# A change to a kernel

A Trainium2 kernel in raw Bass. Each change is traced through the code before it is run; then its result is given, and at the end why.

## The inputs

The reference program's inputs, by name, type and shape:

~~~text
x: float32 [2048, 256]
adj: int32 [2048, 2048]
L0_gnn_x2: float32 [2048, 256]
L0_gnn_v: float32 [2048, 256]
L1_gnn_in_W: float32 [256, 256]
L1_gnn_in_b: float32 [256]
L1_gnn_out_W: float32 [256, 256]
L1_gnn_out_b: float32 [256]
L1_gnn_r_W: float32 [256, 768]
L1_gnn_r_b: float32 [256]
L1_gnn_z_W: float32 [256, 768]
L1_gnn_z_b: float32 [256]
L1_gnn_h_W: float32 [256, 768]
L1_gnn_h_b: float32 [256]
L1_gnn_o1_W: float32 [256, 256]
L1_gnn_o1_b: float32 [256]
L1_gnn_o2_W: float32 [256, 256]
L1_gnn_o2_b: float32 [256]
L2_gnn_W_self: float32 [256, 256]
L2_gnn_b_self: float32 [256]
L2_gnn_W_nb: float32 [256, 256]
L2_gnn_b_nb: float32 [256]
L2_gnn_W_comb: float32 [512, 256]
L2_gnn_b_comb: float32 [256]
L3_gnn_WQ: float32 [256, 256]
L3_gnn_WK: float32 [256, 256]
L3_gnn_WV: float32 [256, 256]
L3_gnn_we: float32 [1, 32]
L3_gnn_be: float32 [1]
~~~

## The kernel

This version passes the check below. Parts that the changes do not touch are left out, as marked.

~~~python
from contextlib import ExitStack
import concourse.bass as bass
from concourse import mybir
ALU = mybir.AluOpType
ACT = mybir.ActivationFunctionType
F32 = mybir.dt.float32
F16 = mybir.dt.float16
BF16 = mybir.dt.bfloat16
I32 = mybir.dt.int32
AX_X = mybir.AxisListType.X
P = 128
N = 2048
D = 256
H = 8
HD = D // H
NT = N // P
DC = D // P
CW = 512
NC = N // CW
# ... lines 20 to 24 left out
def split_halves(nc, eng, hi, lo, src, scale, hi_done):
    nc.vector.tensor_scalar(hi, src, scale, None, ALU.mult).then_inc(hi_done[0], 1)
    hi_done[1] += 1
    eng.wait_ge(hi_done[0], hi_done[1])
    return nc.vector.scalar_tensor_tensor(lo, src, scale, hi, ALU.mult, ALU.subtract)
HG = P // HD
def stack_head(queue, h, stack, hi, lo, order, done):
    fc, r = divmod(h, HG)
    for g, half in enumerate(order):
        queue.dma_start(stack[g * HD:(g + 1) * HD, h, :],
                        (hi, lo)[half][r * HD:(r + 1) * HD, fc, :]).then_inc(done, 16)
    return 16 * len(order)
# ... lines 37 to 43 stand in the diff
    LAST = PAIRS - 1
    TW = 1024 if hard else 512
    TC = N // TW
    SC = 2
    SW = N // SC
    NB = 4
    CREDIT = 2 * SC * H
    BANKS = [0, 1] if hard else [0, 1, 2, 0, 1, 2, 0, 2]
    EARLY = 2 if hard else 3
    OB = 2 if hard else 1
    low = -2.0 ** 60 if hard else -BIG
    PT = F16 if hard else F32
    with ExitStack() as ctx:
        def sb(n, shape, dt):
            return ctx.enter_context(nc.sbuf_tensor(name + n, shape, dt))
        def sem(n):
            return ctx.enter_context(nc.semaphore(name + n))
        mask = sb("mask", [P, 2, N], F32)
        S = sb("S", [P, NB, N], F32)
        pt_hi = sb("pt_hi", [P, 2, N], F16)
        pt_lo = None if hard else sb("pt_lo", [P, 2, N], F16)
        mn = sb("mn", [P, NB, SC], F32)
        sums = sb("sums", [P, 2, H], F32)
        rinv = sb("rinv", [P, 2, H], F32)
# ... lines 68 to 74 stand in the diff
        adj_landed = [sem(f"adj_landed{b}") for b in range(2)]
        adj_used = sem("adj_used")
        scores_ready = sem("scores_ready")
        masked = sem("masked")
        probs_ready = sem("probs_ready")
        transposed = sem("transposed")
# ... lines 81 to 92 stand in the diff
        x_landed = sem("x_landed") if x_rows is not None else None
        beside_landed = sem("beside_landed") if beside else None
        passed_dve = sem("passed_dve")
        passed_pool = sem("passed_pool")
# ... lines 97 to 100 left out
        def bank(b, c):
            n = (TC * b + c) % len(BANKS)
            back = next(d for d in range(1, len(BANKS) + 1) if BANKS[(n - d) % len(BANKS)] == BANKS[n])
            return BANKS[n], back
        def bank_free(pe, i, j, c):
            u, b = spot(i, j)[:2]
            back = bank(b, c)[1]
            if hard:
                pe.wait_ge(half_read[c], u + 1)
                return
            units, user = divmod(c - back, TC)
            if user == TC - 1:
                pe.wait_ge(last_used, 2 + u + units + 1)
            else:
                pe.wait_ge(banks_used, (TC - 1) * (2 + u + units) + user + 1)
# ... lines 116 to 129 left out
        def _(sp):
            if stacks:
                for h in range(1, H):
                    for stack in stacks:
                        stack_head(sp, h, *stack, stack_landed[h - 1])
            if x_rows is not None:
                for landed in stack_landed:
                    sp.wait_ge(landed, 16 * 4 * len(stacks))
                sp.dma_start(X[:], x_rows).then_inc(x_landed, 16)
                for dst, src in beside:
                    sp.dma_start(dst, src).then_inc(beside_landed, 16)
            with sp.Fori(1, PAIRS) as i:
                for b in range(2):
                    sp.wait_ge(adj_used, 2 * i + b - 1)
                    sp.dma_start(adj_in[:, b, :],
                                 adj_tiles[bass.ds(2 * i + b, 1)].rearrange("o p n -> (o p) n")
                                 ).then_inc(adj_landed[b], 16)
            if beside:
# ... lines 148 to 157 stand in the diff
                        pool.wait_ge(adj_landed[b], 16 * i)
                    pool.wait_ge(masked, CREDIT + SC * H * (2 * i + b - 1))
                    pool.sem_inc(passed_pool, 1)
                    nc.gpsimd.tensor_scalar(mask[:, b, :], adj_in[:, b, :], 0.0, low, ALU.is_le, ALU.mult
                                            ).then_inc(unbiased, 1)
                    pool.wait_ge(unbiased, 2 * i + b + 1)
                    pool.sem_inc(passed_pool, 1)
                    nc.gpsimd.tensor_scalar(mask[:, b, :], mask[:, b, :], score_bias, None, ALU.add
                                            ).then_inc(adj_used, 1)
                pool.wait_ge(first_mask, 1)
                pool.sem_inc(adj_used, 1)
                make_mask(0, 1)
                with pool.Fori(1, PAIRS) as i:
                    for b in range(2):
                        make_mask(i, b)
# ... lines 173 to 181 stand in the diff
                    u, b, h, q = spot(i, j)
                    at = (j // H + 1) % 2
                    cols = slice(h * MW, (h + 1) * MW)
                    if h == 0:
# ... lines 186 to 190 left out
                        pool.sem_inc(passed_pool, 1)
                    part = nc.gpsimd.tensor_scalar(mask[:, at, cols], adj_in[:, at, cols], 0.0, low, ALU.is_le,
                                                   ALU.mult)
                    if h == PARTS - 1:
# ... lines 195 to 201 stand in the diff
                pool.wait_ge(first_mask, 1)
                pool.sem_inc(adj_used, 1)
                pair(0, False)
# ... lines 205 to 208 left out
        def _(pe):
            def scores(i, j, chunks):
                u, b, h, q = spot(i, j)
                if stacks and 0 < j < H and chunks[0] == 0 and (not isinstance(i, int) or i == 0):
                    pe.wait_ge(stack_landed[h - 1], 16 * 4 * len(stacks))
                for c in chunks:
                    pe.wait_ge(masked, CREDIT - SC + SC * u + c + 1)
                    for k in range(SW // CW):
                        col = c * SW + k * CW
                        last = nc.tensor.matmul(ps_S[:, c, k * CW:(k + 1) * CW],
                                                qs[:, h, bass.ds(q * P, P)] if not isinstance(q, int)
                                                else qs[:, h, q * P:(q + 1) * P],
                                                ks[:, h, col:col + CW], start=True, stop=True)
                    last.then_inc(scores_ready, 1)
            def flip(i, j, c):
                u, b, h, q = spot(i, j)
                src = hot[:, b % NB, :] if hard else S[:, b % NB, :]
                at, back = bank(b, c)
                pe.wait_ge(probs_ready, (NB if hard else 0) + u + 1)
                bank_free(pe, i, j, c)
                for k in range(TW // P):
                    last = nc.tensor.transpose(ps_T[:, at, k * P:(k + 1) * P],
                                               src[:, c * TW + k * P:c * TW + (k + 1) * P], ident[:])
                last.then_inc(transposed, 1)
            def weigh(i, j):
                u, b, h, q = spot(i, j)
                if hard:
                    for c in range(TC):
                        pe.wait_ge(half_read[c], u + 2)
                else:
                    pe.wait_ge(banks_used, (TC - 1) * (2 + u + 1))
# ... lines 240 to 242 left out
                halves = [pt_hi] if hard else [pt_hi, pt_lo]
                for t in range(NT):
                    for half in halves:
                        last = nc.tensor.matmul(ps_O[:, (j // H) % OB, h, :], half[:, b % 2, t * P:(t + 1) * P],
                                                vs[:, t, h, :], start=(t == 0 and half is pt_hi),
                                                stop=(t == NT - 1 and half is halves[-1]))
                last.then_inc(pv_done, 1)
            def slot(i, j):
# ... lines 251 to 257 left out
                if valid(i, j):
                    for c in range(EARLY, TC):
                        flip(i, j, c)
                if valid(i, j + 3):
                    scores(i, j + 3, [0])
# ... lines 263 to 269 stand in the diff
            run(pe, prologue, slot)
        @block.scalar
        def _(act):
            def exponent(i, j):
                u, b, h, q = spot(i, j)
                at = b % NB
                act.wait_ge(masked, CREDIT + SC * (u + 1))
                if hard:
                    act.wait_ge(transposed, TC * (u + 1))
                    nc.scalar.activation(hot[:, at, :], S[:, at, :], ACT.Exp, bias=mn[:, at, 1:2],
# ... lines 280 to 283 left out
            def high(i, j, c):
                u, b, h, q = spot(i, j)
                act.wait_ge(transposed, NB * TC + TC * u + c + 1)
                if c == 0:
                    act.wait_ge(pv_done, u + 1)
                nc.scalar.activation(pt_hi[:, b % 2, c * TW:(c + 1) * TW], ps_T[:, bank(b, c)[0], :], ACT.Copy
                                     ).then_inc(half_read[c] if hard else hi_ready, 1)
            def copy_last(i, j):
                u, b, h, q = spot(i, j)
                act.wait_ge(pool_low, u + 1)
                nc.scalar.activation(pt_full[:, b % 2, :], ps_T[:, bank(b, TC - 1)[0], :], ACT.Copy
                                     ).then_inc(last_used, 1)
            def low_out(i, j):
                u, b, h, q = spot(i, j)
                act.wait_ge(pv_done, 2 + u + 1)
                nc.scalar.activation(o_low[:, (j // H) % 2, :, :], ps_O[:, (j // H) % OB, :, HD:2 * HD], ACT.Copy
                                     ).then_inc(olow_ready, 1)
            def slot(i, j):
                if not hard and valid(i, j):
                    for c in range(TC - 1):
                        high(i, j, c)
# ... lines 305 to 312 stand in the diff
            def prologue():
                if hard:
                    act.sem_inc(half_read[0], 1)
                    act.sem_inc(probs_ready, NB)
                else:
                    act.sem_inc(last_used, 2)
# ... lines 319 to 321 left out
        def _(dve):
            def mask_chunk(i, j, c):
# ... lines 324 to 326 left out
                if c == 0:
                    if hard:
                        dve.wait_ge(probs_ready, u + 1)
                    else:
                        dve.wait_ge(transposed, TC * (u + 1))
# ... lines 332 to 334 left out
                dve.sem_inc(passed_dve, 1)
                cols = slice(c * SW, (c + 1) * SW)
                nc.vector.tensor_tensor_reduce(S[:, b % NB, cols], ps_S[:, c, :], mask[:, (j // H) % 2, cols], -scale,
                                               mn[:, b % NB, 0:1] if c else -scale * low / 2 if hard else 3.0e38,
                                               ALU.add, ALU.min, accum_out=mn[:, b % NB, c:c + 1]).then_inc(masked, 1)
            def take_half(i, j):
                u, b, h, q = spot(i, j)
                dve.wait_ge(transposed, NB * TC + TC * (u + 1))
                dve.wait_ge(pv_done, u + 1)
                nc.vector.tensor_copy(pt_hi[:, b % 2, TW:2 * TW], ps_T[:, bank(b, 1)[0], :]).then_inc(half_read[1], 1)
# ... lines 345 to 351 stand in the diff
                u, b, h, q = spot(i, j)
                at = (j // H) % 2
                dve.wait_ge(olow_ready, q + 1)
                nc.vector.tensor_tensor(o_sum[:, at], ps_O[:, (j // H) % OB, :, 0:HD], o_low[:, at], ALU.add
                                        ).then_inc(o_used, 1)
                if not hard:
                    nc.vector.reciprocal(rinv[:, at, :], sums[:, at, :]).then_inc(tail, 1)
            def normalise(i, j):
# ... lines 360 to 363 left out
                nc.vector.tensor_tensor(o_sum[:, at], o_sum[:, at],
                                        rinv[:, at, :].rearrange("p (h o) -> p h o", o=1).broadcast_to([P, H, HD]),
                                        ALU.mult).then_inc(tail, 1)
            def add_to_x(i, j):
                u, b, h, q = spot(i, j)
                at = (j // H) % 2
                if hard:
# ... lines 371 to 373 left out
                if x_rows is not None:
                    dve.wait_ge(x_landed, 16)
                xq = X[:, q, :] if isinstance(q, int) else X[:, bass.ds(q, 1), :].rearrange("p o d -> p (o d)")
                nc.vector.scalar_tensor_tensor(xq, o_sum[:, at].rearrange("p h d -> p (h d)"), out_scale, xq,
                                               ALU.mult, ALU.add)
            def slot(i, j):
# ... lines 380 to 384 left out
                if not hard and valid(i, j):
                    low_half(i, j, 0)
                    low_half(i, j, 1)
                if hard and valid(i, j):
                    take_half(i, j)
                if ending and not hard:
# ... lines 391 to 393 left out
                if not hard and valid(i, j):
# ... lines 395 to 397 left out
            def prologue():
                dve.sem_inc(masked, CREDIT)
                if hard:
                    dve.sem_inc(half_read[1], 1)
                else:
                    dve.sem_inc(banks_used, 2 * (TC - 1))
                dve.sem_inc(o_used, OB)
                first = nc.vector.tensor_scalar(mask[:, 0, :], adj_in[:, 0, :], 0.0, low, ALU.is_le, ALU.mult)
                if hard:
                    first.then_inc(unbiased, 1)
                    dve.wait_ge(unbiased, 1)
                    first = nc.vector.tensor_scalar(mask[:, 0, :], mask[:, 0, :], score_bias, None, ALU.add)
                first.then_inc(first_mask, 1)
                dve.wait_ge(first_mask, 1)
                for j in range(2):
# ... lines 413 to 419 stand in the diff
        def sb(n, shape, dt):
            return ctx.enter_context(nc.sbuf_tensor(name + n, shape, dt))
        def sem(n):
            return ctx.enter_context(nc.semaphore(name + n))
# ... lines 424 to 428 left out
        if update is not None:
            jobs, func, bias, YT = update
            ps_y = ctx.enter_context(nc.psum_tensor(name + "ps_y", [P, 4, CW], F32))
            ps_back = ctx.enter_context(nc.psum_tensor(name + "ps_back", [P, 2, 2, D], F32))
# ... lines 433 to 442 left out
        if XT is not None:
            ps = ctx.enter_context(nc.psum_tensor(name + "ps", [P, 2, CW], F32))
            flipped = sem("flipped")
            read = sem("read")
# ... lines 447 to 464 stand in the diff
                for n in range(2 * c, 2 * c + 2):
                    pe.wait_ge(y_ready, DC * (c + 1))
                    if n >= 2:
                        pe.wait_ge(x_updated, n - 1)
                    for k in range(2):
                        t = 2 * n + k
                        for fc in range(DC):
                            last = nc.tensor.transpose(ps_back[:, n % 2, k, fc * P:(fc + 1) * P],
                                                       YT[:, fc, t * P:(t + 1) * P], ident[:])
                    last.then_inc(y_back, 1)
            if update is not None:
                for c in range(NC):
                    for oc in range(DC):
# ... lines 478 to 480 left out
                        for k, (W, src) in enumerate(jobs):
                            for kc in range(DC):
                                last = nc.tensor.matmul(ps_y[:, n % 4, :], W[:, kc, oc * P:(oc + 1) * P],
                                                        src[:, kc, c * CW:(c + 1) * CW], start=(k == 0 and kc == 0),
# ... lines 485 to 489 left out
            if beside is not None:
                beside.products(pe)
            if XT is not None:
                for n, (fc, c) in enumerate(groups):
# ... lines 494 to 496 left out
                    for k in range(CW // P):
                        last = nc.tensor.transpose(ps[:, n % 2, k * P:(k + 1) * P],
                                                   X[:, c * (CW // P) + k, fc * P:(fc + 1) * P], ident[:])
                    last.then_inc(flipped, 1)
        @block.scalar
        def _(act):
            if update is not None:
                for n in range(NC * DC):
                    c, oc = divmod(n, DC)
                    act.wait_ge(y_made, n + 1)
                    nc.scalar.activation(YT[:, oc, c * CW:(c + 1) * CW], ps_y[:, n % 4, :], func,
                                         bias=bias[:, oc:oc + 1], scale=1.0).then_inc(y_ready, 1)
            if beside is not None:
                beside.copy_biases(act)
# ... lines 511 to 513 left out
            if beside is not None:
                beside.copies(act)
            if XT is not None:
                for n, (fc, c) in enumerate(groups):
                    act.wait_ge(flipped, n + 1)
                    nc.scalar.activation(XT[:, fc, c * CW:(c + 1) * CW], ps[:, n % 2, :], ACT.Copy
                                         ).then_inc(read, 1)
        @block.vector
        def _(dve):
            nc.vector.memset(eps[:], EPS).then_inc(eps_done, 1)
            if beside is not None:
                beside.bias_columns(dve)
# ... lines 526 to 529 left out
            for n in range(NT // 2):
                pair = slice(2 * n, 2 * n + 2)
                if update is not None:
                    dve.wait_ge(y_back, n + 1)
                    nc.vector.tensor_tensor(X[:, pair, :], ps_back[:, n % 2], X[:, pair, :], ALU.add
                                            ).then_inc(x_updated, 1)
                    dve.wait_ge(x_updated, n + 1)
                for t in range(2 * n, 2 * n + 2):
                    nc.vector.bn_stats(stats[:, t, :], X[:, t, :]).then_inc(stats_done, 1)
# ... lines 539 to 544 left out
            for t in range(NT):
                nc.vector.tensor_scalar(X[:, t, :], X[:, t, :], mean_var[:, t, 0:1], rstd[:, t:t + 1],
                                        ALU.subtract, ALU.mult).then_inc(normed, 1)
            if halves is not None:
                dve.wait_ge(normed, NT)
                nc.vector.tensor_scalar(halves[:, :, 0, :], X[:, :, :], STATE_SCALE, None, ALU.mult
                                        ).then_inc(hi_done, 1)
                dve.wait_ge(hi_done, 1)
                nc.vector.scalar_tensor_tensor(halves[:, :, 1, :], X[:, :, :], STATE_SCALE, halves[:, :, 0, :],
                                               ALU.mult, ALU.subtract)
            if beside is not None:
                beside.degree_parts(dve)
def gated_loads(ins, G, bload, gate_bias):
    loads = [(bload[:, s, :], ins[f"L1_gnn_{n}_b"]) for s, n in enumerate(("in", "out"))]
    for g, n in enumerate("rzh"):
        loads.append((G[:, :, g, :], ins[n + "WT"].rearrange("(c p) f -> p c f", p=P)))
        loads.append((gate_bias[:, g, :], ins[f"L1_gnn_{n}_b"]))
    return loads
class GatedWeights:
    EACH = GATES * D // 2
    def __init__(self, nc, ctx, ins, G, bload, cparts, sel):
        def sb(n, shape, dt):
            return ctx.enter_context(nc.sbuf_tensor("gw_" + n, shape, dt))
        def sem(n):
            return ctx.enter_context(nc.semaphore("gw_" + n))
        self.nc, self.ins, self.bload, self.cparts, self.sel = nc, ins, bload, cparts, sel
        self.Gflat = G[:].rearrange("p c g f -> p c (g f)")
        self.W = [sb("W0", [P, DC, D], F32), sb("W1", [P, DC, D], F32)]
        self.bcol = sb("bcol", [P, 2, DC, 6], F32)
        self.c_all = sb("c_all", [6, GATES * D], F32)
        self.piece = sb("piece", [6, 3, GATES * D], BF16)
        self.ps = ctx.enter_context(nc.psum_tensor("gw_ps", [P, 2, 2, CW], F32))
        self.psc = ctx.enter_context(nc.psum_tensor("gw_psc", [6, 2, CW], F32))
        self.landed = sem("landed")
# ... lines 579 to 584 left out
    def load(self, sp):
        for s, n in enumerate(("in", "out")):
            sp.dma_start(self.W[s][:], self.ins[f"L1_gnn_{n}_W"].rearrange("(c p) f -> p c f", p=P)
                         ).then_inc(self.landed, 16)
    def products(self, pe):
# ... lines 590 to 598 left out
        pe.wait_ge(self.landed, 16 * 2)
        for n in range(2 * DC):
# ... lines 601 to 603 left out
            for half in range(2):
                for kc in range(DC):
                    last = nc.tensor.matmul(self.ps[:, n % 2, half, 0:EACH], self.W[s][:, kc, fc * P:(fc + 1) * P],
# ... lines 607 to 609 left out
    def copy_biases(self, act):
        act.wait_ge(self.cmade, 1)
        for dst in (self.c_all[:], self.piece[:, 0, :]):
            self.nc.scalar.activation(dst.rearrange("p (a e) -> p a e", a=2), self.psc[:, :, 0:self.EACH], ACT.Copy
# ... lines 614 to 619 left out
    def link(self, dve, ins):
        ins.then_inc(self.chain, 1)
        self.count += 1
        dve.wait_ge(self.chain, self.count)
    def bias_columns(self, dve):
        nc = self.nc
        self.link(dve, nc.vector.memset(self.bcol[:], 0.0))
        for s in range(2):
            b = self.bload[:, s, :].rearrange("p (c o) -> p c o", o=1).broadcast_to([P, DC, 3])
            ins = nc.vector.tensor_copy(self.bcol[:, s, :, 3 * s:3 * s + 3], b)
        self.link(dve, ins)
# ... lines 631 to 640 left out
def soft_inputs(nc, xT, x2T, v, adj, adj_in, ks_stack, qs_stack, vs, in_scale):
    with ExitStack() as ctx:
        def sb(n, shape, dt):
            return ctx.enter_context(nc.sbuf_tensor("si_" + n, shape, dt))
        def sem(n):
            return ctx.enter_context(nc.semaphore("si_" + n))
        raw = [sb(f"raw{n}", [P, DC, N], F32) for n in range(2)]
        raw_v = sb("raw_v", [P, NT * H, HD], F32)
        landed = [[sem(f"landed{n}_{fc}") for fc in range(DC)] for n in range(2)]
# ... lines 650 to 655 left out
        stacks = (ks_stack, qs_stack)
        @block.sync
        def _(sp):
            for fc in range(DC):
                for n, src in enumerate((x2T, xT)):
                    sp.dma_start(raw[n][:, fc, :], src[fc * P:(fc + 1) * P, :]).then_inc(landed[n][fc], 16)
# ... lines 662 to 667 left out
            for b in range(2):
                sp.dma_start(adj_in[:, b, :], adj[b * P:(b + 1) * P, :]).then_inc(adj_landed, 16)
# ... lines 670 to 672 left out
        def _(dve):
            for fc in range(DC):
                for n, (stack, hi, lo, order) in enumerate(stacks):
                    dve.wait_ge(landed[n][fc], 16)
# ... lines 677 to 681 left out
def build_adjacency(nc, adj, stage, A, AT, halves, kept, deg_rows, ident16):
# ... lines 683 to 685 left out
    with ExitStack() as ctx:
# ... lines 687 to 691 left out
        landed = [ctx.enter_context(nc.semaphore(f"ba_landed{b}")) for b in range(2)]
# ... lines 693 to 701 left out
        def _(sp):
            for t in range(NT):
                if t >= 2:
                    sp.wait_ge(cast, t - 1)
                sp.dma_start(stage[:, t % 2, :], adj_tiles[t]).then_inc(landed[t % 2], 16)
        @block.scalar
        def _(act):
            for t in range(NT):
                act.wait_ge(landed[t % 2], 16 * (t // 2 + 1))
# ... lines 711 to 762 left out
def gated_steps(nc, A, AT, ST, halves, G, cparts, deg_rows, gate_bias, ident, work, kept):
    with ExitStack() as ctx:
        def sb(n, shape, dt):
            return ctx.enter_context(nc.sbuf_tensor("gs_" + n, shape, dt))
        def sem(n):
            return ctx.enter_context(nc.semaphore("gs_" + n))
# ... lines 769 to 790 left out
        TB = NT // 2
        TC = TB // NC
# ... lines 793 to 810 left out
        def _(pe):
            pe.sem_inc(gate_read, 2)
            pe.sem_inc(gate_ready, 1)
# ... lines 814 to 823 left out
            def chunk(s, c, n, first, last_chunk):
# ... lines 825 to 827 left out
                for m in range(MB):
                    if summed_before(s, c, m) is not None:
                        continue
                    src, fc = (AT, A)[m // DC], m % DC
# ... lines 832 to 841 left out
                for g in range(GATES):
# ... lines 843 to 845 left out
                    for oc in range(DC):
                        k = g * DC + oc
                        pe.wait_ge(gate_read, GB * n + k + 1)
                        pe.sem_inc(passed_pe, 1)
# ... lines 850 to 853 left out
                        if g < 2:
                            for kc in range(DC):
                                nc.tensor.matmul(out, G[:, 2 * DC + kc, g, cols], ST[:, kc, columns(c)],
                                                 start=False, stop=False)
                        for m in range(MB):
                            pe.wait_ge(msg_ready, 1 + MB * n + m + 1)
                            last = nc.tensor.matmul(out, G[:, m, g, cols], msg[:, m, :], start=False,
                                                    stop=(g < 2 and m == MB - 1))
                        if g == 2:
                            pe.wait_ge(rs_ready, DC * (n + 1))
                            for kc in range(DC):
                                last = nc.tensor.matmul(out, G[:, 2 * DC + kc, g, cols], r[:, kc, :],
# ... lines 866 to 869 left out
        def _(act):
            act.sem_inc(msg_ready, 1)
            def high(s, banks, late):
                for x, b in enumerate(banks):
                    act.wait_ge(flipped, turn(s, late, x) + 1)
                    nc.scalar.activation(halves[:, 2 * b:2 * b + 2, 0, :],
                                         ps_T[:, b % 2, :].rearrange("p (k f) -> p k f", k=2), ACT.Copy,
                                         scale=STATE_SCALE).then_inc(hi_done, 1)
            def chunk(s, c, n, first, last_chunk):
                if first:
                    high(s, LATE, True)
                for m in range(MB):
# ... lines 882 to 884 left out
                    else:
                        act.sem_inc(summed, 1)
# ... lines 887 to 891 left out
                for g, (out, func) in enumerate(((r, ACT.Sigmoid), (z, ACT.Sigmoid), (cand, ACT.Tanh))):
                    if last_chunk and g == GATES - 1:
                        high(s, EARLY, False)
# ... lines 895 to 901 left out
        def _(dve):
            dve.sem_inc(delta, 1)
            dve.sem_inc(lo_done, 2)
            def low_half(s, banks, late):
                for x, b in enumerate(banks):
                    dve.wait_ge(hi_done, turn(s, late, x) + 1)
                    nc.vector.scalar_tensor_tensor(halves[:, 2 * b:2 * b + 2, 1, :],
                                                   ps_T[:, b % 2, :].rearrange("p (k f) -> p k f", k=2), STATE_SCALE,
                                                   halves[:, 2 * b:2 * b + 2, 0, :], ALU.mult, ALU.subtract
                                                   ).then_inc(lo_done, 1)
            def chunk(s, c, n, first, last_chunk):
                if first:
                    low_half(s, LATE, True)
                st = ST[:, :, columns(c)]
                for oc in range(DC):
                    dve.wait_ge(gate_read, 2 + GB * n + oc + 1)
                    nc.vector.tensor_tensor(r[:, oc, :], r[:, oc, :], ST[:, oc, columns(c)], ALU.mult
# ... lines 919 to 928 left out
def feature_matmul(nc, name, YT, jobs, funcs, beside=()):
    func, bias = funcs
    with ExitStack() as ctx:
        ps = ctx.enter_context(nc.psum_tensor(name + "ps", [P, 4, CW], F32))
        made = ctx.enter_context(nc.semaphore(name + "made"))
        read = ctx.enter_context(nc.semaphore(name + "read"))
        if beside:
            loaded = ctx.enter_context(nc.semaphore(name + "loaded"))
        block = ctx.enter_context(nc.Block())
        banks = [(c, oc) for c in range(NC) for oc in range(DC)]
        if beside:
            @block.sync
            def _(sp):
                for dst, src in beside:
                    sp.dma_start(dst, src).then_inc(loaded, 16)
                sp.wait_ge(loaded, 16 * len(beside))
        @block.tensor
        def _(pe):
            for n, (c, oc) in enumerate(banks):
                if n >= 4:
                    pe.wait_ge(read, n - 3)
                for k, (W, XT) in enumerate(jobs):
                    for kc in range(DC):
                        last = nc.tensor.matmul(ps[:, n % 4, :], W[:, kc, oc * P:(oc + 1) * P],
                                                XT[:, kc, c * CW:(c + 1) * CW], start=(k == 0 and kc == 0),
                                                stop=(k == len(jobs) - 1 and kc == DC - 1))
                last.then_inc(made, 1)
        @block.scalar
        def _(act):
            for n, (c, oc) in enumerate(banks):
                act.wait_ge(made, n + 1)
                nc.scalar.activation(YT[:, oc, c * CW:(c + 1) * CW], ps[:, n % 4, :], func,
                                     bias=bias[:, oc:oc + 1], scale=1.0).then_inc(read, 1)
class MeanWeights:
    def __init__(self, nc, ctx, srcs, Wx, Wa, bias):
        def sb(n, shape, dt):
            return ctx.enter_context(nc.sbuf_tensor("mw_" + n, shape, dt))
        self.nc, self.srcs, self.Wx, self.Wa, self.bias = nc, srcs, Wx, Wa, bias
        self.WT = [sb("WT0", [P, DC, D], F32), sb("WT1", [P, DC, D], F32)]
        self.C = sb("C", [P, 2 * DC, D], F32)
        self.b = sb("b", [P, 2, DC], F32)
        self.bc = sb("bc", [P, DC], F32)
        self.ps = ctx.enter_context(nc.psum_tensor("mw_ps", [P, 2, DC, D], F32))
        self.psb = ctx.enter_context(nc.psum_tensor("mw_psb", [P, DC], F32))
        self.landed = ctx.enter_context(nc.semaphore("mw_landed"))
        self.made = ctx.enter_context(nc.semaphore("mw_made"))
    def load(self, sp):
        W_selfT, b_self, W_nbT, b_nb, W_comb, b_comb = self.srcs
        for s, (w, bb) in enumerate(((W_selfT, b_self), (W_nbT, b_nb))):
            sp.dma_start(self.WT[s][:], w.rearrange("(c p) f -> p c f", p=P)).then_inc(self.landed, 16)
            sp.dma_start(self.b[:, s, :], bb).then_inc(self.landed, 16)
        sp.dma_start(self.C[:], W_comb.rearrange("(c p) f -> p c f", p=P)).then_inc(self.landed, 16)
        sp.dma_start(self.bc[:], b_comb).then_inc(self.landed, 16)
    def products(self, pe):
        nc, C = self.nc, self.C
        pe.wait_ge(self.landed, 16 * 6)
# ... lines 985 to 996 left out
    def copies(self, dve):
        nc = self.nc
        dve.wait_ge(self.made, 1)
        nc.vector.tensor_copy(self.Wx[:], self.ps[:, 0])
        nc.vector.tensor_copy(self.Wa[:], self.ps[:, 1])
        dve.wait_ge(self.landed, 16 * 6)
        nc.vector.tensor_tensor(self.bias[:], self.psb[:], self.bc[:], ALU.add)
def mean_neighbours(nc, AT, halves, agg, deg_rows, ones16, weights):
    with ExitStack() as ctx:
# ... lines 1006 to 1019 left out
        def _(pe):
            for c in range(NC):
# ... lines 1022 to 1028 left out
                for fc in range(DC):
                    for t in range(NT):
                        for half in range(2):
                            last = nc.tensor.matmul(ps[:, c % 2, fc, :], halves[:, t, half, fc * P:(fc + 1) * P],
# ... lines 1033 to 1038 left out
        def _(dve):
            for c in range(NC):
# ... lines 1041 to 1045 left out
                dve.wait_ge(chain, 2 * c + 2)
                for fc in range(DC):
                    dve.wait_ge(made, DC * c + fc + 1)
                    nc.vector.tensor_tensor(agg[:, fc, c * CW:(c + 1) * CW], ps[:, c % 2, fc, :], rdeg[:, c % 2, :],
# ... lines 1050 to 1063 stand in the diff
        we_col = sb("we_col", [P, 2], F32)
        zero = sb("zero", [P, 1], F32)
        be_raw = sb("be_raw", [P, 1], F32)
# ... lines 1067 to 1072 stand in the diff
        hi_done = [sem("hi_done"), 0]
        high_done = sem("high_done")
        halves_done = sem("halves_done")
        stacked = sem("stacked")
        vmade = sem("vmade")
        vread = sem("vread")
        block = ctx.enter_context(nc.Block())
# ... lines 1080 to 1093 stand in the diff
                total += 16
            for m, (n, stack, order) in enumerate(((1, ks, K_ORDER), (0, qs, Q_ORDER))):
                for oc in range(DC):
                    sp.wait_ge(halves_done, m * EACH + NC * (oc + 1))
# ... lines 1098 to 1101 left out
        def _(pe):
            def project(ms):
                for m in ms:
# ... lines 1105 to 1107 left out
                    for kc in range(DC):
                        last = nc.tensor.matmul(ps[:, m % 4, :], W[n][:, kc, oc * P:(oc + 1) * P],
                                                XT[:, kc, c * CW:(c + 1) * CW], start=(kc == 0),
                                                stop=(kc == DC - 1))
                    last.then_inc(made, 1)
            def values(ts):
                for t in ts:
                    if t >= 2:
                        pe.wait_ge(vread, t - 1)
                    for kc in range(DC):
# ... lines 1118 to 1125 stand in the diff
        @block.scalar
        def _(act):
            act.wait_ge(consts, 1)
            for m, (n, oc, c) in enumerate(banks):
                act.wait_ge(made, m + 1)
                cols = slice(c * CW, (c + 1) * CW)
                nc.scalar.activation(full[n][:, oc, cols], ps[:, m % 4, :], ACT.Identity,
                                     bias=(zero[:] if n == 0 else we_col[:, 1:2]),
                                     scale=(q_scale if n == 0 else SCALING * k_scale)).then_inc(read, 1)
# ... lines 1135 to 1137 left out
        def _(dve):
# ... lines 1139 to 1145 left out
            def values(ts):
                for t in ts:
                    dve.wait_ge(vmade, t + 1)
                    pv = psv[:, t % 2, 0:D].rearrange("p (h d) -> p h d", h=H)
                    split_halves(nc, dve, vs[:, t, :, 0:HD], vs[:, t, :, HD:2 * HD], pv, v_scale, hi_done
                                 ).then_inc(vread, 1)
            dve.wait_ge(landed, 16 * LOADS)
            nc.vector.memset(zero[:], 0.0)
            nc.vector.tensor_scalar(score_bias[:], be_raw[:], q_scale * k_scale, None, ALU.mult)
            nc.vector.tensor_scalar(we_col[:, 1:2], we_col[:, 0:1], k_scale, None, ALU.mult).then_inc(consts, 1)
# ... lines 1156 to 1159 left out
def move(nc, name, pairs):
    with ExitStack() as ctx:
        moved = ctx.enter_context(nc.semaphore(name + "moved"))
        block = ctx.enter_context(nc.Block())
        @block.sync
        def _(sp):
            for dst, src in pairs:
                sp.dma_start(dst, src).then_inc(moved, 16)
            sp.wait_ge(moved, 16 * len(pairs))
def resnorm_kernel(nc, ins, out, spill):
    rows = "(t p) d -> p t d"
    ctx = ExitStack()
    with ctx:
        def sb(scope, name, shape, dt):
            return scope.enter_context(nc.sbuf_tensor(name, shape, dt))
        ident = sb(ctx, "ident", [P, P], F32)
        ident16 = sb(ctx, "ident16", [P, P], F16)
        ones16 = sb(ctx, "ones16", [P, P], F16)
        sel = sb(ctx, "sel", [6, 3], F32)
        move(nc, "consts", [(ident[:], ins["c_ident"]), (ident16[:], ins["c_ident16"]), (ones16[:], ins["c_ones"]),
                            (sel[:], ins["c_sel"])])
        X = sb(ctx, "X", [P, NT, D], F32)
        work = X[:].rearrange("p t d -> p (t d)")
# ... lines 1183 to 1188 stand in the diff
        def two_halves(room):
            both = room.bitcast(F16).rearrange("p (s c n) -> p s c n", s=2, c=DC)
            return both[:, 0], both[:, 1]
        IN_SCALE = 16.0
        with ExitStack() as att:
            qs = sb(att, "qs0", [P, H, N], F16)
            ks = sb(att, "ks0", [P, H, N], F16)
            vs = sb(att, "vs0", [P, NT, H, 2 * HD], F16)
            adj_in = sb(att, "adj_in0", [P, 2, N], I32)
            k_hi, k_lo = two_halves(side)
            q_hi, q_lo = two_halves(work)
# ... lines 1200 to 1206 stand in the diff
            AT = sb(graph, "AT", [P, NT, N], F16)
# ... lines 1208 to 1216 stand in the diff
                build_adjacency(nc, ins["adj"], work.bitcast(I32).rearrange("p (b n) -> p b n", b=2), A, AT, halves,
# ... lines 1218 to 1232 stand in the diff
                YT = sb(mean, "YT", [P, DC, N], F32)
                Wx = sb(mean, "Wx", [P, DC, D], F32)
                Wa = sb(mean, "Wa", [P, DC, D], F32)
                mb = sb(mean, "mb", [P, DC], F32)
                srcs = (ins["WselfT"], ins["L2_gnn_b_self"], ins["WnbT"], ins["L2_gnn_b_nb"],
# ... lines 1238 to 1244 stand in the diff
            ks = sb(att, "ks3", [P, H, N], F16)
# ... lines 1246 to 1255 stand in the diff
      "WQT": "L3_gnn_WQ", "WKT": "L3_gnn_WK", "WVT": "L3_gnn_WV"}
_PLAIN = ["x", "adj", "L0_gnn_v", "L1_gnn_in_W", "L1_gnn_in_b", "L1_gnn_out_W", "L1_gnn_out_b", "L1_gnn_r_b",
          "L1_gnn_z_b", "L1_gnn_h_b", "L1_gnn_o1_b", "L1_gnn_o2_b", "L2_gnn_b_self", "L2_gnn_b_nb",
          "L2_gnn_W_comb", "L2_gnn_b_comb", "L3_gnn_we", "L3_gnn_be"]
def kernel(**inputs):
# ... lines 1261 to 1265 left out
    host.update({n: _np.ascontiguousarray(_np.asarray(inputs[s]).T) for n, s in _T.items()})
# ... lines 1267 to 1269 left out
    host["L3_gnn_we"] = host["L3_gnn_we"].reshape(32, 1)
# ... lines 1271 to 1284 left out
~~~

## The check

Each version is built for the chip and then run in the instruction-level simulator with its race detector on. The run must end, and the outputs must be finite and agree with the reference within bounds. A version can fail by a data race, a semaphore race, a deadlock, NaN or inf, wrong values, a read of memory that it has not written, or a refusal by the build. The simulator fills memory that was never written with NaN and refuses most reads of bytes that still belong to an earlier tile. The race detector takes semaphore waits and drains, with what follows from them, as order. Queue order serves between TensorE's matmuls and transposes, except in the row-tile case below; on another engine it does not order a compute instruction's write after an earlier compute instruction's read, whatever the distance. It also counts as data races, when nothing orders them, two engines on one PSUM bank and 32-partition quadrant, reads included; two matmuls from different row tiles of one tiling mode into one bank and quadrant; and two Pool instructions in which different Q7 cores both read or both write the same 16 partitions, the cores being counted from each operand's start partition. A wait on an engine's compute instruction covers its earlier compute instructions. Most reads of SBUF or PSUM bytes last written under another tensor's name are refused, padding included.

## Change 1, to the kernel above

~~~diff
--- before.py
+++ after.py
@@ -37,7 +37,7 @@
 Q_ORDER = (0, 0, 1, 1)
 K_ORDER = (0, 1, 0, 1)
 def masked_attention(nc, name, qs, ks, vs, X, adj_in, adj, hard, scale, out_scale, score_bias,
-                     hot=None, stacks=(), x_rows=None, beside=()):
+                     ident, hot=None, stacks=(), x_rows=None, beside=()):
     adj_tiles = adj.rearrange("(t p) n -> t p n", p=P)
     PAIRS = NT // 2
     UNITS = 2 * H
@@ -68,7 +68,6 @@
         o_low = sb("o_low", [P, 2, H, HD], F32)
         o_sum = sb("o_sum", [P, 2, H, HD], F32)
         pt_full = None if hard else sb("pt_full", [P, 2, TW], F32)
-        ident = sb("ident", [P, P], PT)
         ps_S = ctx.enter_context(nc.psum_tensor(name + "psS", [P, SC, SW], F32))
         ps_T = ctx.enter_context(nc.psum_tensor(name + "psT", [P, max(BANKS) + 1, TW], PT))
         ps_O = ctx.enter_context(nc.psum_tensor(name + "psO", [P, OB, H, 2 * HD], F32))
@@ -81,12 +80,12 @@
         hi_ready = sem("hi_ready")
         last_used = sem("last_used")
         banks_used = sem("banks_used")
+        pool_high = sem("pool_high")
         pool_low = sem("pool_low")
         half_read = [sem(f"half_read{c}") for c in range(2)]
         pv_done = sem("pv_done")
         olow_ready = sem("olow_ready")
         o_used = sem("o_used")
-        ident_ready = sem("ident_ready")
         unbiased = sem("unbiased") if hard else None
         first_mask = sem("first_mask")
         stack_landed = [sem(f"stack_landed{h}") for h in range(1, H)] if stacks else []
@@ -148,10 +147,6 @@
                 sp.wait_ge(beside_landed, 16 * len(beside))
         @block.gpsimd
         def _(pool):
-            pool.memset(ident[:], 0.0).then_inc(ident_ready, 1)
-            pool.wait_ge(ident_ready, 1)
-            pool.affine_select(out=ident[:], in_=ident[:], compare_op=ALU.not_equal, fill=1.0, base=0,
-                               pattern=[[-1, P]], channel_multiplier=1).then_inc(ident_ready, 1)
             if hard:
                 def make_mask(i, b):
                     if not isinstance(i, int):
@@ -173,9 +168,11 @@
             else:
                 PARTS = 4
                 MW = N // PARTS
-                def low_last(i, j):
+                def split_last(i, j):
                     u, b, h, q = spot(i, j)
                     pool.wait_ge(last_used, 2 + u + 1)
+                    nc.gpsimd.tensor_copy(pt_hi[:, b % 2, N - TW:N], pt_full[:, b % 2, :]).then_inc(pool_high, 1)
+                    pool.wait_ge(pool_high, u + 1)
                     nc.gpsimd.tensor_tensor(pt_lo[:, b % 2, N - TW:N], pt_full[:, b % 2, :], pt_hi[:, b % 2, N - TW:N],
                                             ALU.subtract).then_inc(pool_low, 1)
                 def mask_part(i, j):
@@ -195,7 +192,7 @@
                         part.then_inc(adj_used, 1)
                 def pair(i, last):
                     for j in range(UNITS):
-                        low_last(i, j)
+                        split_last(i, j)
                         if j % H < PARTS and not (last and j >= H):
                             mask_part(i, j)
                 pool.sem_inc(pool_low, 2)
@@ -263,7 +260,6 @@
             def prologue():
                 pe.sem_inc(transposed, NB * TC)
                 pe.sem_inc(pv_done, 2)
-                pe.wait_ge(ident_ready, 2)
                 for j in range(2):
                     scores(0, j, [0, 1])
                 scores(0, 2, [0])
@@ -305,8 +301,9 @@
                 if valid(i, j + 1):
                     exponent(i, j + 1)
                 if valid(i, j):
-                    high(i, j, 0 if hard else TC - 1)
-                    if not hard:
+                    if hard:
+                        high(i, j, 0)
+                    else:
                         copy_last(i, j)
                 if previous(i, j, 1) and (j - 1) % H == H - 1:
                     low_out(i, j - 1)
@@ -345,7 +342,7 @@
             def low_half(i, j, c):
                 u, b, h, q = spot(i, j)
                 cols = slice(c * TW, (c + 1) * TW)
-                dve.wait_ge(hi_ready, TC * u + c + 1)
+                dve.wait_ge(hi_ready, (TC - 1) * u + c + 1)
                 nc.vector.tensor_tensor(pt_lo[:, b % 2, cols], ps_T[:, bank(b, c)[0], :], pt_hi[:, b % 2, cols],
                                         ALU.subtract).then_inc(banks_used, 1)
             def add_halves(i, j):
@@ -413,7 +410,8 @@
                     for c in range(SC):
                         mask_chunk(0, j, c)
             run(dve, prologue, slot)
-def layer_norm(nc, name, X, ident=None, XT=None, halves=None, saved=None, beside=None, update=None):
+def layer_norm(nc, name, X, ident=None, XT=None, halves=None, saved=None, beside=None, update=None,
+               loads=()):
     SAVES = 4
     PART = NT // SAVES
     with ExitStack() as ctx:
@@ -447,18 +445,24 @@
             hi_done = sem("hi_done")
         if saved is not None:
             written = sem("written")
+        if loads:
+            loaded = sem("loaded")
         block = ctx.enter_context(nc.Block())
         groups = [(fc, c) for c in range(NC) for fc in range(DC)]
         @block.sync
         def _(sp):
             if beside is not None:
                 beside.load(sp)
+            for dst, src in loads:
+                sp.dma_start(dst, src).then_inc(loaded, 16)
             if saved is not None:
                 for k in range(SAVES):
                     tiles = slice(k * PART, (k + 1) * PART)
                     sp.wait_ge(normed, (k + 1) * PART)
                     sp.dma_start(saved[:, tiles, :], X[:, tiles, :]).then_inc(written, 16)
                 sp.wait_ge(written, 16 * SAVES)
+            if loads:
+                sp.wait_ge(loaded, 16 * len(loads))
         @block.tensor
         def _(pe):
             def back(c):
@@ -1050,14 +1054,14 @@
                                             ALU.mult).then_inc(read, 1)
                 if c == 1:
                     mean_weights.copies(dve)
-def hard_inputs(nc, XT, adj, adj_in, WQT, WKT, WVT, we, be, qs, ks, vs, score_bias, q_scale, k_scale, v_scale):
+def hard_inputs(nc, XT, adj, adj_in, WQT, WK, WVT, we, be, qs, ks, vs, score_bias, q_scale, k_scale, v_scale):
     SCALING = float(HD) ** -0.5
     with ExitStack() as ctx:
         def sb(n, shape, dt):
             return ctx.enter_context(nc.sbuf_tensor("hi_" + n, shape, dt))
         def sem(n):
             return ctx.enter_context(nc.semaphore("hi_" + n))
-        W = [sb(f"W{n}", [P, DC, D], F32) for n in range(3)]
+        W = [sb("WQ", [P, DC, D], F32), WK, sb("WV", [P, DC, D], F32)]
         full = [sb(f"full{n}", [P, DC, N], F32) for n in range(2)]
         hi = [sb(f"hi{n}", [P, DC, N], F16) for n in range(2)]
         lo = [sb(f"lo{n}", [P, DC, N], F16) for n in range(2)]
@@ -1067,6 +1071,7 @@
         ps = ctx.enter_context(nc.psum_tensor("hi_ps", [P, 4, CW], F32))
         psv = ctx.enter_context(nc.psum_tensor("hi_psv", [P, 2, CW], F32))
         landed = sem("landed")
+        w_landed = sem("w_landed")
         consts = sem("consts")
         made = sem("made")
         read = sem("read")
@@ -1080,14 +1085,14 @@
         banks = [(n, oc, c) for n in (1, 0) for oc in range(DC) for c in range(NC)]
         EACH = NC * DC
         V_FIRST = NT // 4
-        LOADS = 3 + 5
+        LOADS = 5
         @block.sync
         def _(sp):
-            for n in (1, 2, 0):
-                sp.dma_start(W[n][:], (WQT, WKT, WVT)[n].rearrange("(c p) f -> p c f", p=P)).then_inc(landed, 16)
             for g in range(4):
                 sp.dma_start(we_col[g * HD:(g + 1) * HD, 0:1], we).then_inc(landed, 16)
             sp.dma_start(be_raw[:], be.rearrange("(o d) -> o d", o=1).broadcast_to([P, 1])).then_inc(landed, 16)
+            for dst, w in ((W[2], WVT), (W[0], WQT)):
+                sp.dma_start(dst[:], w.rearrange("(c p) f -> p c f", p=P)).then_inc(w_landed, 16)
             total = 0
             for b in range(2):
                 sp.dma_start(adj_in[:, b, :], adj[b * P:(b + 1) * P, :]).then_inc(stacked, 16)
@@ -1118,8 +1123,8 @@
                         last = nc.tensor.matmul(psv[:, t % 2, 0:D], XT[:, kc, t * P:(t + 1) * P], W[2][:, kc, :],
                                                 start=(kc == 0), stop=(kc == DC - 1))
                     last.then_inc(vmade, 1)
-            pe.wait_ge(landed, 16 * LOADS)
             project(range(EACH))
+            pe.wait_ge(w_landed, 16 * 2)
             values(range(V_FIRST))
             project(range(EACH, 2 * EACH))
             values(range(V_FIRST, NT))
@@ -1183,6 +1188,7 @@
         saved = spill.rearrange(rows, p=P)
         G = sb(ctx, "G", [P, 3 * DC, GATES, D], F32)
         side = G[:].rearrange("p c g f -> p (c g f)")[:, 0:DC * N]
+        WK = G[:].rearrange("p c g f -> p (c g f)")[:, DC * N:DC * (N + D)].rearrange("p (c f) -> p c f", c=DC)
         cparts = sb(ctx, "cparts", [6, GATES * D], BF16)
         gate_bias = sb(ctx, "gate_bias", [P, GATES, DC], F32)
         bload = sb(ctx, "bload", [P, 2, DC], F32)
@@ -1200,7 +1206,7 @@
             stacks = ((ks, k_hi, k_lo, K_ORDER), (qs, q_hi, q_lo, Q_ORDER))
             soft_inputs(nc, ins["xT"], ins["x2T"], ins["L0_gnn_v"], ins["adj"], adj_in, *stacks, vs, IN_SCALE)
             masked_attention(nc, "a0_", qs, ks, vs, X, adj_in, ins["adj"], False,
-                             float(HD) ** -0.5 / IN_SCALE ** 2, 1.0 / IN_SCALE, None, stacks=stacks,
+                             float(HD) ** -0.5 / IN_SCALE ** 2, 1.0 / IN_SCALE, None, ident, stacks=stacks,
                              x_rows=ins["x"].rearrange(rows, p=P),
                              beside=gated_loads(ins, G, bload, gate_bias))
         with ExitStack() as graph:
@@ -1208,9 +1214,13 @@
             halves = sb(graph, "halves", [P, NT, 2, D], F16)
             ST = sb(graph, "ST", [P, DC, N], F32)
             deg_rows = sb(graph, "deg_rows", [6, N], F16)
+            o1 = sb(graph, "o1", [P, DC, D], F32)
+            ob = sb(graph, "ob", [P, 2, DC], F32)
             with ExitStack() as between:
                 gated = GatedWeights(nc, between, ins, G, bload, cparts, sel)
-                layer_norm(nc, "n0_", X, ident, ST, halves, saved, gated)
+                layer_norm(nc, "n0_", X, ident, ST, halves, saved, gated,
+                           loads=[(o1[:], ins["o1T"].rearrange("(c p) f -> p c f", p=P)),
+                                  (ob[:, 0, :], ins["L1_gnn_o1_b"]), (ob[:, 1, :], ins["L1_gnn_o2_b"])])
             with ExitStack() as propagation:
                 A = sb(propagation, "A", [P, NT, N], F16)
                 kept = propagation.enter_context(nc.psum_tensor("kept", [P, 2 * DC, CW], F32))
@@ -1218,15 +1228,10 @@
                                 kept, deg_rows, ident16)
                 gated_steps(nc, A, AT, ST, halves, G, cparts, deg_rows, gate_bias, ident, work, kept)
             with ExitStack() as read_out:
-                o1 = sb(read_out, "o1", [P, DC, D], F32)
                 o2 = sb(read_out, "o2", [P, DC, D], F32)
-                ob = sb(read_out, "ob", [P, 2, DC], F32)
                 HT = sb(read_out, "HT", [P, DC, N], F32)
-                move(nc, "ld1", [(o1[:], ins["o1T"].rearrange("(c p) f -> p c f", p=P)),
-                                 (o2[:], ins["o2T"].rearrange("(c p) f -> p c f", p=P)),
-                                 (ob[:, 0, :], ins["L1_gnn_o1_b"]),
-                                 (ob[:, 1, :], ins["L1_gnn_o2_b"])])
-                feature_matmul(nc, "r1_", HT, [(o1, ST)], (ACT.Tanh, ob[:, 0, :]), beside=[(X[:], saved)])
+                feature_matmul(nc, "r1_", HT, [(o1, ST)], (ACT.Tanh, ob[:, 0, :]),
+                               beside=[(o2[:], ins["o2T"].rearrange("(c p) f -> p c f", p=P)), (X[:], saved)])
                 layer_norm(nc, "n1_", X, ident, ST, halves, update=([(o2, HT)], ACT.Identity, ob[:, 1, :], ST))
             with ExitStack() as mean:
                 agg = sb(mean, "agg", [P, DC, N], F32)
@@ -1238,7 +1243,8 @@
                         ins["L2_gnn_W_comb"], ins["L2_gnn_b_comb"])
                 mean_neighbours(nc, AT, halves, agg, deg_rows, ones16, (srcs, Wx, Wa, mb))
                 XT = side.rearrange("p (c n) -> p c n", c=DC)
-                layer_norm(nc, "n2_", X, ident, XT, update=([(Wx, ST), (Wa, agg)], ACT.Relu, mb, YT))
+                layer_norm(nc, "n2_", X, ident, XT, update=([(Wx, ST), (Wa, agg)], ACT.Relu, mb, YT),
+                           loads=[(WK, ins["WKT"].rearrange("(c p) f -> p c f", p=P))])
         Q_SCALE, K_SCALE, V_SCALE = 64.0, 256.0, 64.0
         with ExitStack() as att:
             qs = sb(att, "qs3", [P, H, N], F16)
@@ -1246,10 +1252,10 @@
             vs = sb(att, "vs3", [P, NT, H, 2 * HD], F16)
             score_bias = sb(att, "score_bias", [P, 1], F32)
             adj_in = sb(att, "adj_in3", [P, 2, N], I32)
-            hard_inputs(nc, XT, ins["adj"], adj_in, ins["WQT"], ins["WKT"], ins["WVT"], ins["L3_gnn_we"],
+            hard_inputs(nc, XT, ins["adj"], adj_in, ins["WQT"], WK, ins["WVT"], ins["L3_gnn_we"],
                         ins["L3_gnn_be"], qs, ks, vs, score_bias, Q_SCALE, K_SCALE, V_SCALE)
             masked_attention(nc, "a3_", qs, ks, vs, X, adj_in, ins["adj"], True, 2.0 ** 66, 1.0 / (V_SCALE * H),
-                             score_bias[:], hot=side.bitcast(F16).rearrange("p (b n) -> p b n", b=4))
+                             score_bias[:], ident16, hot=side.bitcast(F16).rearrange("p (b n) -> p b n", b=4))
         layer_norm(nc, "n3_", X, saved=out.rearrange(rows, p=P))
 _T = {"xT": "x", "x2T": "L0_gnn_x2", "rWT": "L1_gnn_r_W", "zWT": "L1_gnn_z_W", "hWT": "L1_gnn_h_W",
       "o1T": "L1_gnn_o1_W", "o2T": "L1_gnn_o2_W", "WselfT": "L2_gnn_W_self", "WnbT": "L2_gnn_W_nb",
~~~

### Trace

1. The diff in order, without judgement.
 - `masked_attention` takes `ident` as an argument. The local `ident` tensor, `ident_ready`, the Pool memset and affine_select and PE's `pe.wait_ge(ident_ready, 2)` go.
 - Semaphore `pool_high` is new.
 - Pool's `low_last` becomes `split_last`: a `tensor_copy` from `pt_full` into the last 512 columns of `pt_hi`, then the subtract into `pt_lo`.
 - ScalarE's soft slot drops `high(i, j, TC - 1)` and keeps `copy_last`.
 - VectorE's `low_half` counts `hi_ready` by `TC - 1`.
 - `layer_norm` gains `loads` and `loaded`.
 - `hard_inputs` takes a preloaded `WK`, adds `w_landed`, sets `LOADS = 5` and moves PE's weight wait.
 - `WK` is a view of `G`. `o1` and `ob` move to the `graph` scope and are loaded in `n0_`; `o2` is loaded beside `r1_`; `WK` is loaded in `n2_`.

2. Identity. `ps_T` has dtype `PT`: F32 in soft, F16 in hard. The calls pass `ident` (F32) and `ident16` (F16), matching the dtypes of `S` in soft and of `hot`, a view bitcast to F16. Both are written by `move(nc, "consts", ...)`, whose queue ends on `sp.wait_ge(moved, 16 * len(pairs))`, long before the attention. The only printed wait on `ident_ready` outside Pool is removed with its increments. This closes.

3. `hi_ready` counts. In soft, TW = 512, TC = 4, NB = 4, so `range(TC - 1)` is chunks 0, 1, 2: three increments per unit. `low_half` waits for 3u + c + 1: for u = 0 the values 1, 2, 3; for u = 1 the values 4, 5, 6; for u = 15 the last is 48. Each matches its own chunk. No deadlock arises here.

4. Pool's new copy. It is SBUF to SBUF, fp32 to fp16, with no PSUM operand, so it is legal for Pool. Does writing `pt_hi[:, b % 2, 1536:2048]` collide with PE's earlier `weigh` of unit u-2? ScalarE's `high(i, j, 0)` waits `pv_done >= u + 1`; with the two credits from PE's prologue that covers unit u-2. `copy_last` follows on ScalarE and raises `last_used`; Pool waits `last_used >= 2 + u + 1`. The chain orders the write after the read. The subtract then waits `pool_high >= u + 1`, which has no credit and is raised once a unit, so the copy is complete. Both Pool instructions serve the same partitions on the same cores. This closes.

5. What did the removed `high(i, j, TC - 1)` carry besides its write? Its wait: `act.wait_ge(transposed, NB * TC + TC * u + c + 1)` with c = 3, i.e. 16 + 4u + 4. The remaining calls wait for 16 + 4u + 1, + 2 and + 3. `copy_last` itself reads:
 `act.wait_ge(pool_low, u + 1)`
 `nc.scalar.activation(pt_full[:, b % 2, :], ps_T[:, bank(b, TC - 1)[0], :], ACT.Copy)`
 `pool_low` has two credits, so this wait covers Pool's work on unit u-2 only; it protects `pt_full`, not `ps_T`. Is the fourth transpose group ordered before this read by anything else?

6. Trip u = 0. For b = 0, c = 3: n = 3, BANKS[3] = 0, back = 3, the previous user being chunk 0 of the same unit. `flip(0, 0, 3)` waits `banks_used >= 3 * 2 + 0 + 1 = 7`, with six credits: VectorE must finish `low_half` of chunk 0. That in turn follows ScalarE's `high` of chunk 0. So the fourth flip starts after VectorE's read, while ScalarE proceeds through chunks 1 and 2 with waits of 18 and 19 on `transposed`. The fourth flip brings `transposed` to 20, and no wait in `high` for u = 0 now asks for 20. `copy_last` waits `pool_low >= 1`, already met by the credit 2.

7. Could `exponent(i, j + 1)`, which sits between, supply the order? It waits `masked >= CREDIT + SC * (u + 2)`. `masked` comes from VectorE, whose soft wait in `mask_chunk` is `transposed >= TC * (u' + 1)`; with 16 credits and u' = u + 1 that covers unit u-3 only. The scores feeding it come earlier on PE as well: the prologue issues both chunks for units 0 and 1, so for u = 0 the masks of unit 1 are made in VectorE's prologue, before any need for flip 3. The tail of `exponent` is left out at four lines, the first of which finishes the `hot` activation; the printed wait gives no such order. At the very last unit `valid(i, j + 1)` can be false, and then even that call is absent.

8. Middle trip, u = 5, b odd: n = 7, BANKS[7] = 2, back = 2, so the previous user is chunk 1. PE waits `banks_used >= 3 * 7 + 2 = 23`. ScalarE waits up to `transposed >= 16 + 20 + 3 = 39`; flip 3 makes it 40. `copy_last` waits `pool_low >= 6`, i.e. unit 3. The same gap repeats in the other bank and at u = 15 too. PE's later reuse of the bank waits `last_used`, which orders the next write after this read, but never this write before the read.

9. Consequence. ScalarE reads bank 0 or 2 over all partitions while PE's transposes into it are unordered with the read. The Trainium skill's PSUM page says that a TensorE write and a ScalarE read on one bank and quadrant at once collide, reads needing a semaphore guard by bank. ScalarE might also see the old chunk 0 or 1 data, giving wrong values, but the missing order itself is what the race detector reports.

10. `WK`. `G` holds 6 * 3 * 256 = 4608 floats; `WK` spans 4096 to 4608, after `side`. `n2_` writes `XT` into `side` only, and gated use of `G` is over. The load ends on `sp.wait_ge(loaded, 16)`. K projections need no weight wait then; `values` and Q projections follow `pe.wait_ge(w_landed, 16 * 2)`. Five `landed` loads (four `we_col`, one `be_raw`) match `LOADS = 5`. This closes.

11. `o1`, `ob`, `o2`. `n0_` waits for all three loads; `r1_` waits for `o2` and `X` before `n1_` uses them. The move keeps 2064 bytes more per partition live during propagation, where `A` and `AT` alone take 131072; the buffers of `gated_steps` and `build_adjacency` are left out, so the total cannot be formed.

12. Weighing. The count changes, Pool copy and moved loads close on printed lines. The fault is the lost wait for chunk 3's transposes before `copy_last`; it occurs from the first unit, on every schedule, in the first attention. A space refusal stays possible but unsupported. The forecast is a data race on PSUM between PE's `flip(i, j, 3)` and ScalarE's `copy_last`.

Verdict before the run: it fails with a data race (chance of passing: 5 in 100).

### Result

The version failed with a data race.

~~~text
PsumBankConflict: PSUM bank conflict (core 0): Activation READ(a0_psT) and the earlier PE WRITE(a0_psT) both use PSUM bank 4, partitions 0-31, and nothing orders them: the earlier instruction is PE instruction #28 and engine Activation is only synchronized with PE instructions through #22.
Prior Instruction I-566 :  PE Matmult out=[dt.float32@a0_psT_set+384:[[1536, 128], [1, 128]]] in=[dt.float32@ident_set:[[128, 128], [1, 128]], dt.float32@a0_S_set+1920:[[8192, 128], [1, 128]]] start_tensor_calc=True stop_tensor_calc=True is_transpose=True tile_size=(128, 128) tile_position=(0, 0)  update:S[a0_transposed]++1
Current Instruction I-2982 : ACT Activation wait:S[a0_pool_low]>=1 out=[dt.float32@a0_pt_full_set:[[1024, 128], [1, 512]]] in=[dt.float32@a0_psT_set:[[1536, 128], [1, 512]], 0, 1, 0] func=ActivationFunctionType.Copy  update:S[a0_last_used]++1
~~~

## Trying a fix

Steps 5 and 6 found it: I-566 is the last transpose of chunk 3, unit 0 (`a0_S` 1920 = 1536 + 384, `a0_psT` at 384); I-2982 is `copy_last`, holding only `a0_pool_low` >= 1. PSUM bank 4 is `ps_T` index 0. `copy_last` must carry the lost wait itself.

~~~diff
--- before.py
+++ after.py
@@ -287,4 +287,5 @@
             def copy_last(i, j):
                 u, b, h, q = spot(i, j)
+                act.wait_ge(transposed, NB * TC + TC * (u + 1))
                 act.wait_ge(pool_low, u + 1)
                 nc.scalar.activation(pt_full[:, b % 2, :], ps_T[:, bank(b, TC - 1)[0], :], ACT.Copy
~~~

For unit 0 the wait asks for 16 + 4 = 20, which only `flip(0, 0, 3)` supplies, and for unit 15 it asks for 80. The removed `high` made the same wait at the same place, so no new deadlock is expected. Pool's copy stays ordered through `last_used`, `pool_low` and `pv_done`. The remaining risk is a second fault behind the first, in left-out waits of `weigh` or in the moved loads. Chance of passing: 88 in 100.

The patched version passed the check.

The run confirms that the restored `transposed` wait removes the reported conflict and that no second fault shows in the simulator; the patched version was not run on a chip. The patch cures the fault. It adds no more order than the read needs, since the value is the one that `high(i, j, TC - 1)` asked for, and keeps every part of the change, Pool's copy included.

## Why change 1 failed

Two engines may not share a PSUM bank and quadrant unordered. The check states this, and the Trainium skill's PSUM page says why: a TensorE write meeting a ScalarE read raises `PSUM_COLLISION`. On a chip the result could be wrong when the two overlap, and the read would return stale values if it came before the write (not run). Before the change, the wait inside `high(i, j, TC - 1)` protected `copy_last`.

The trace in hindsight. The forecast was right. Steps 5 and 6 decided it: the removed call's wait was listed with the call, and its number was compared with what the remaining waits reach.

Recounted: banks 0 and 2, `banks_used` 7 and 23, and 39 against 40 at u = 5 agree with the code.

Step 7 rested partly on the left-out tail of `exponent`; the message, which synchronizes ScalarE only through PE instruction #22, settles that it gave no order. Step 11 left the space total open; the patched version keeps those buffers and passes, so that doubt closes.

To carry over. When a call is removed or moved to another engine, list the waits inside it and check that each later access that relied on them, in PSUM or in SBUF, is still ordered, by its own wait or through other waits, after the access that it must follow. A semaphore that guards only the destination does not order the source.
